# A change to a kernel

A Trainium2 kernel in Tile for eight cores. Each change is traced through the code before it is run; then its result is given, and at the end why.

## The inputs

From the reference program:

~~~python
kernel_name = 'mk_prb_d1_jaxref_r4_27c7b6'
~~~

The reference program's inputs, by name, type and shape, before any split over the cores:

~~~text
L0_attn_x: bfloat16 [4, 1024, 256]
L0_attn_W: bfloat16 [512, 256]
L0_ffn_Wq: bfloat16 [256, 256]
L0_ffn_Wk_c: bfloat16 [256, 64]
L0_ffn_Wv_c: bfloat16 [256, 64]
L0_ffn_Wk: bfloat16 [64, 256]
L0_ffn_Wv: bfloat16 [64, 256]
L0_ffn_Wo: bfloat16 [256, 256]
L0_ffn_W_shared_in: bfloat16 [256, 1024]
L0_ffn_W_shared_out: bfloat16 [512, 256]
L0_ffn_W1_shared: bfloat16 [256, 1024]
L0_ffn_W2_experts: bfloat16 [8, 512, 256]
L0_ffn_Wg_gate: bfloat16 [256, 2]
L0_ffn_We_gate: bfloat16 [256, 8]
L0_ffn_group_bias: bfloat16 [2]
L0_ffn_expert_bias: bfloat16 [8]
L0_ffn_norm1_w: bfloat16 [256]
L0_ffn_norm2_w: bfloat16 [256]
~~~

## The kernel

This version passes the check below. Lines that stand in the diff are not repeated here, as marked.

~~~python
import numpy as np
import concourse.bass as bass
import concourse.tile as tile
from concourse import mybir
BF = mybir.dt.bfloat16
HF = mybir.dt.float16
F32 = mybir.dt.float32
ALU = mybir.AluOpType
ACTF = mybir.ActivationFunctionType
AX = mybir.AxisListType
SHIFT2 = 30.0
def input_shard_spec():
    return {"L0_attn_x": (("core_a", "core_b"), None, None)}
def _tables():
    inv = 1.0 / 10000.0 ** (np.arange(0, 16, 2, dtype=np.float64) / 16)
    pos = np.arange(1024, dtype=np.float64)
    ang = pos[:, None] * inv[None, :]
    sin, cos = np.sin(ang), np.cos(ang)
    c16 = np.repeat(cos, 2, axis=1).T
    sgn = np.where(np.arange(16) % 2 == 0, -1.0, 1.0)[:, None]
    s16 = np.repeat(sin, 2, axis=1).T * sgn
    tk, tq = [], []
    for h in range(2):
        own = np.concatenate([np.arange(128) + 128 * (2 * i + h) for i in range(4)])
        oth = np.concatenate([np.arange(128) + 128 * (2 * i + 1 - h) for i in range(4)])
        order = np.concatenate([own, oth])
        t = np.concatenate([c16[:, order], s16[:, order]], 0)
        tk.append(np.tile(t, (4, 1)))
        cq = np.tile(c16[:, own], (8, 1)) * 0.25
        sq = np.tile(s16[:, own], (8, 1)) * 0.25
        tq.append(np.stack([cq, sq], 1))
    tk = np.stack(tk).astype(np.float16)
    tq = np.stack(tq).astype(np.float16)
    k = np.arange(128)
    tri = (k[:, None] <= k[None, :]).astype(np.float16)
    msk = np.stack([np.stack([tri, np.full((128, 128), float(h))], 1) for h in range(2)]).astype(np.float16)
    return tk, tq, msk
def kernel(tc, ins, outs):
    nc = tc.nc
    out = outs[0]
    I = {k.replace("L0_", ""): v for k, v in ins.items()}
    tk_np, tq_np, msk_np = _tables()
    d_tk = nc.inline_tensor(tk_np, name="tabk")
    d_tq = nc.inline_tensor(tq_np, name="tabq")
    d_msk = nc.inline_tensor(msk_np, name="maskd")
# ... lines 46 to 62 stand in the diff
        x = I["attn_x"][0].rearrange("(i t p) d -> t p i d", t=2, p=128)
# ... lines 64 to 115 stand in the diff
        kd = wkab[0:64, :, 1, :].rearrange("p h (e t) -> p h e t", t=2)
        nc.vector.tensor_copy(kd[:, :, :, 0], wk_s[:, :, :, 1])
        nc.vector.tensor_copy(kd[:, :, :, 1], wk_s[:, :, :, 0])
        wqa = cst.tile([128, 32, 2, 16], BF, name="wqa")
        wqb = cst.tile([128, 32, 2, 16], BF, name="wqb")
        wq_v = wq_n[:].rearrange("p k (h e) -> p (k h) e", e=16)
        wq_s = wq_n[:].rearrange("p k (h e t) -> p (k h) e t", e=8, t=2)
        for dup in range(2):
            nc.gpsimd.tensor_copy(wqa[:, :, dup, :], wq_v)
            qd = wqb[:, :, dup, :].rearrange("p h (e t) -> p h e t", t=2)
            nc.gpsimd.tensor_copy(qd[:, :, :, 0], wq_s[:, :, :, 1])
            nc.gpsimd.tensor_copy(qd[:, :, :, 1], wq_s[:, :, :, 0])
# ... lines 128 to 139 stand in the diff
            nc.gpsimd.tensor_tensor(o, t[:], mh[:, 0:n], op=ALU.pow)
        xn = cst.tile([128, 8, 256], HF, name="xn")
# ... lines 142 to 406 stand in the diff
~~~

## The check

Each version is built for the chip and then run in the instruction-level simulator with its race detector on. The run must end, and the outputs must be finite and agree with the reference within bounds. A version can fail by a data race, a semaphore race, a deadlock, NaN or inf, wrong values, a read of memory that it has not written, or a refusal by the build. The simulator fills memory that was never written with NaN and refuses most reads of bytes that still belong to an earlier tile. Tile gives a tile its slot at its first write; tiles of one tag take their slots in the order in which the code first writes them, while other ready work may be reordered; a deadlock over slots is found when the kernel is built.

## Change 1, to the kernel above

~~~diff
--- before.py
+++ after.py
@@ -46,17 +46,28 @@
     d_idh = nc.inline_tensor(np.eye(128, dtype=np.float16), name="ident16")
     d_idf = nc.inline_tensor(np.eye(128, dtype=np.float32), name="ident32")
     tl = (np.arange(4)[None, :] < np.arange(4)[:, None]).astype(np.float32)
-    d_tl = nc.inline_tensor(np.broadcast_to(tl.reshape(1, 16), (128, 16)).copy(), name="trilow")
+    d_tl = nc.inline_tensor(np.broadcast_to(tl.reshape(1, 1, 16), (128, 2, 16)).copy(), name="trilow")
     from contextlib import ExitStack
     with ExitStack() as es:
         cst = es.enter_context(tc.sbuf_pool(name="cst", bufs=1))
         work = es.enter_context(tc.sbuf_pool(name="work", bufs=2))
-        pp = es.enter_context(tc.sbuf_pool(name="pp", bufs=4))
-        ps_sc = es.enter_context(tc.psum_pool(name="ps_sc", bufs=2))
-        ps_pv = es.enter_context(tc.psum_pool(name="ps_pv", bufs=1))
-        ps_mm = es.enter_context(tc.psum_pool(name="ps_mm", bufs=3))
+        pp = es.enter_context(tc.sbuf_pool(name="pp", bufs=7))
+        ps = es.enter_context(tc.psum_pool(name="ps", bufs=1))
+        uid = [0]
+        def bank(b, shape, dt, nm, nb=1):
+            uid[0] += 1
+            return ps.tile(shape, dt, offset=2048 * b, name=f"{nm}_{uid[0]}")
+        free_banks = [7, 6, 5, 4, 3, 2, 1, 0]
+        rot = [0]
         def mm_tile(shape, dt=F32, nm="mm"):
-            return ps_mm.tile(shape, dt, tag="mm", name=nm)
+            b = free_banks[rot[0] % len(free_banks)]
+            rot[0] += 1
+            return bank(b, shape, dt, nm)
+        sc_rot = [0]
+        def sc_tile():
+            b = 2 * (sc_rot[0] % 3)
+            sc_rot[0] += 1
+            return bank(b, [128, 2, 512], F32, "sc")
         pid = nc.sync.partition_id()
         h = nc.sync.snap(pid % 2, min_val=0, max_val=1)
         ho = nc.sync.snap(1 - h, min_val=0, max_val=1)
@@ -64,52 +75,63 @@
         x_all = cst.tile([128, 8, 256], BF, name="x_all")
         nc.sync.dma_start(out=x_all[:, 0:4, :], in_=x[bass.ds(h, 1)].squeeze(0))
         nc.sync.dma_start(out=x_all[:, 4:8, :], in_=x[bass.ds(ho, 1)].squeeze(0))
+        kp = lambda a: a.rearrange("(k p) c -> p k c", p=128)
         idh = cst.tile([128, 128], HF, name="idh")
         nc.scalar.dma_start(out=idh[:], in_=d_idh[:, :])
         wkvc = cst.tile([128, 2, 128], BF, name="wkvc")
-        nc.scalar.dma_start(out=wkvc[:, :, 0:64], in_=I["ffn_Wk_c"][:, :].rearrange("(k p) c -> p k c", p=128))
-        nc.scalar.dma_start(out=wkvc[:, :, 64:128], in_=I["ffn_Wv_c"][:, :].rearrange("(k p) c -> p k c", p=128))
+        nc.scalar.dma_start(out=wkvc[:, :, 0:64], in_=kp(I["ffn_Wk_c"][:, :]))
+        nc.scalar.dma_start(out=wkvc[:, :, 64:128], in_=kp(I["ffn_Wv_c"][:, :]))
         wk_n = cst.tile([64, 256], BF, name="wk_n")
         nc.scalar.dma_start(out=wk_n[:], in_=I["ffn_Wk"][:, :])
         wq_n = cst.tile([128, 2, 256], BF, name="wq_n")
-        nc.scalar.dma_start(out=wq_n[:], in_=I["ffn_Wq"][:, :].rearrange("(k p) c -> p k c", p=128))
-        wv = cst.tile([128, 256], BF, name="wv")
-        nc.gpsimd.memset(wv[0:64, :], 0.0)
-        nc.gpsimd.dma_start(out=wv[64:128, :], in_=I["ffn_Wv"][:, :])
+        nc.scalar.dma_start(out=wq_n[:], in_=kp(I["ffn_Wq"][:, :]))
         tk = cst.tile([128, 1024], HF, name="tk")
         nc.sync.dma_start(out=tk[:], in_=d_tk[bass.ds(h, 1), :, :].squeeze(0))
         tq = cst.tile([128, 2, 512], HF, name="tq")
         nc.sync.dma_start(out=tq[:], in_=d_tq[bass.ds(h, 1), :, :, :].squeeze(0))
+        wv = cst.tile([128, 256], BF, name="wv")
+        nc.vector.memset(wv[0:64, :], 0.0)
+        nc.scalar.dma_start(out=wv[64:128, :], in_=I["ffn_Wv"][:, :])
         msk = cst.tile([128, 2, 128], HF, name="msk")
         nc.sync.dma_start(out=msk[:], in_=d_msk[bass.ds(h, 1), :, :, :].squeeze(0))
         idf = cst.tile([128, 128], F32, name="idf")
-        nc.gpsimd.dma_start(out=idf[:], in_=d_idf[:, :])
+        nc.sync.dma_start(out=idf[:], in_=d_idf[:, :])
         w_at = cst.tile([128, 4, 256], BF, name="w_at")
-        nc.gpsimd.dma_start(out=w_at[:], in_=I["attn_W"][:, :].rearrange("(k p) c -> p k c", p=128))
+        nc.sync.dma_start(out=w_at[:], in_=kp(I["attn_W"][:, :]))
         wo = cst.tile([128, 2, 256], BF, name="wo")
-        nc.gpsimd.dma_start(out=wo[:], in_=I["ffn_Wo"][:, :].rearrange("(k p) c -> p k c", p=128))
+        nc.sync.dma_start(out=wo[:], in_=kp(I["ffn_Wo"][:, :]))
         n1 = cst.tile([128, 256], BF, name="n1")
-        nc.gpsimd.dma_start(out=n1[:], in_=I["ffn_norm1_w"][:].partition_broadcast(128))
+        nc.sync.dma_start(out=n1[:], in_=I["ffn_norm1_w"][:].partition_broadcast(128))
         n2 = cst.tile([128, 256], BF, name="n2")
-        nc.gpsimd.dma_start(out=n2[:], in_=I["ffn_norm2_w"][:].partition_broadcast(128))
+        nc.sync.dma_start(out=n2[:], in_=I["ffn_norm2_w"][:].partition_broadcast(128))
         gw = cst.tile([128, 2, 10], BF, name="gw")
-        nc.gpsimd.dma_start(out=gw[:, :, 0:2], in_=I["ffn_Wg_gate"][:, :].rearrange("(k p) c -> p k c", p=128))
-        nc.gpsimd.dma_start(out=gw[:, :, 2:10], in_=I["ffn_We_gate"][:, :].rearrange("(k p) c -> p k c", p=128))
+        nc.sync.dma_start(out=gw[:, :, 0:2], in_=kp(I["ffn_Wg_gate"][:, :]))
+        nc.sync.dma_start(out=gw[:, :, 2:10], in_=kp(I["ffn_We_gate"][:, :]))
         gb = cst.tile([128, 10], BF, name="gb")
-        nc.gpsimd.dma_start(out=gb[:, 0:2], in_=I["ffn_group_bias"][:].partition_broadcast(128))
-        nc.gpsimd.dma_start(out=gb[:, 2:10], in_=I["ffn_expert_bias"][:].partition_broadcast(128))
-        trl = cst.tile([128, 16], F32, name="trl")
-        nc.gpsimd.dma_start(out=trl[:], in_=d_tl[:, :])
+        nc.sync.dma_start(out=gb[:, 0:2], in_=I["ffn_group_bias"][:].partition_broadcast(128))
+        nc.sync.dma_start(out=gb[:, 2:10], in_=I["ffn_expert_bias"][:].partition_broadcast(128))
+        trl = cst.tile([128, 2, 16], F32, name="trl")
+        nc.sync.dma_start(out=trl[:], in_=d_tl[:, :, :])
         win = cst.tile([128, 2, 2, 1024], BF, name="win")
-        nc.sync.dma_start(out=win[:, :, 0, :], in_=I["ffn_W_shared_in"][:, :].rearrange("(k p) c -> p k c", p=128))
-        nc.sync.dma_start(out=win[:, :, 1, :], in_=I["ffn_W1_shared"][:, :].rearrange("(k p) c -> p k c", p=128))
+        nc.sync.dma_start(out=win[:, :, 0, :], in_=kp(I["ffn_W_shared_in"][:, :]))
+        nc.sync.dma_start(out=win[:, :, 1, :], in_=kp(I["ffn_W1_shared"][:, :]))
         wso = cst.tile([128, 4, 256], BF, name="wso")
-        nc.sync.dma_start(out=wso[:], in_=I["ffn_W_shared_out"][:, :].rearrange("(k p) c -> p k c", p=128))
+        nc.sync.dma_start(out=wso[:], in_=kp(I["ffn_W_shared_out"][:, :]))
         w2 = cst.tile([128, 4, 8, 256], BF, name="w2")
         for e in range(8):
-            nc.sync.dma_start(out=w2[:, :, e, :], in_=I["ffn_W2_experts"][e].rearrange("(k p) c -> p k c", p=128))
+            nc.sync.dma_start(out=w2[:, :, e, :], in_=kp(I["ffn_W2_experts"][e]))
+        V = cst.tile([128, 8, 16, 32], HF, name="V")
+        nc.gpsimd.memset(V[:, :, :, 16:32].rearrange("p s h e -> p (s h) e"), 1.0)
+        mh = cst.tile([128, 4], F32, name="mh")
+        nc.gpsimd.memset(mh[:], -0.5)
+        sh_neg = cst.tile([128, 1], F32, name="sh_neg")
+        nc.vector.memset(sh_neg[:], -SHIFT2)
+        onesb = cst.tile([128, 1], BF, name="onesb")
+        nc.vector.memset(onesb[:], 1.0)
+        idb = cst.tile([128, 128], BF, name="idb")
+        nc.vector.tensor_copy(idb[:], idh[:])
         wkab = cst.tile([128, 16, 2, 16], BF, name="wkab")
-        nc.gpsimd.memset(wkab[64:128], 0.0)
+        nc.vector.memset(wkab[64:128], 0.0)
         wk_v = wk_n[:].rearrange("p (h e) -> p h e", e=16)
         wk_s = wk_n[:].rearrange("p (h e t) -> p h e t", e=8, t=2)
         nc.vector.tensor_copy(wkab[0:64, :, 0, :], wk_v)
@@ -128,12 +150,6 @@
         wqa_f = wqa[:].rearrange("p (k h) t e -> p k (h t e)", k=2)
         wqb_f = wqb[:].rearrange("p (k h) t e -> p k (h t e)", k=2)
         wkab_f = wkab[:].rearrange("p h t e -> p (h t e)")
-        n1s = cst.tile([128, 256], F32, name="n1s")
-        nc.gpsimd.tensor_scalar(n1s[:], n1[:], 16.0, None, op0=ALU.mult)
-        n2s = cst.tile([128, 256], F32, name="n2s")
-        nc.gpsimd.tensor_scalar(n2s[:], n2[:], 16.0, None, op0=ALU.mult)
-        mh = cst.tile([128, 4], F32, name="mh")
-        nc.gpsimd.memset(mh[:], -0.5)
         def rsqrt(o, i, eps, n):
             t = work.tile([128, n], F32, name=f"rt{n}")
             nc.gpsimd.tensor_scalar(t[:], i, eps, None, op0=ALU.add)
@@ -142,265 +158,347 @@
         xnT = cst.tile([128, 2, 1024], HF, name="xnT")
         mv = cst.tile([128, 8, 2], F32, name="mv")
         rs = cst.tile([128, 8], F32, name="rs")
+        nb = cst.tile([128, 8], F32, name="nb")
         for g in range(2):
+            sl = slice(4 * g, 4 * g + 4)
             for s in range(4 * g, 4 * g + 4):
                 st = work.tile([128, 6], F32, name="st")
                 nc.vector.bn_stats(st[:], x_all[:, s, :])
                 nc.vector.bn_aggr(mv[:, s, :], st[:])
-            rsqrt(rs[:, 4 * g:4 * g + 4], mv[:, 4 * g:4 * g + 4, 1], 1e-5, 4)
+            rsqrt(rs[:, sl], mv[:, sl, 1], 1e-5, 4)
+        for g in range(2):
+            sl = slice(4 * g, 4 * g + 4)
+            nc.vector.scalar_tensor_tensor(nb[:, sl], mv[:, sl, 0], -1.0, rs[:, sl], op0=ALU.mult, op1=ALU.mult)
             for s in range(4 * g, 4 * g + 4):
-                nc.vector.tensor_scalar(xn[:, s, :], x_all[:, s, :], mv[:, s, 0:1], rs[:, s:s + 1], op0=ALU.subtract, op1=ALU.mult)
+                if s % 2 == 0:
+                    nc.vector.tensor_scalar(xn[:, s, :], x_all[:, s, :], mv[:, s, 0:1], rs[:, s:s + 1], op0=ALU.subtract, op1=ALU.mult)
+                else:
+                    nc.scalar.activation(xn[:, s, :], x_all[:, s, :], ACTF.Identity, bias=nb[:, s:s + 1], scale=rs[:, s:s + 1])
             for k in range(2):
                 tp = mm_tile([128, 4, 128], HF, "tp")
                 for j in range(4):
                     nc.tensor.transpose(tp[:, j, :], xn[:, 4 * g + j, k * 128:(k + 1) * 128], idh[:])
-                nc.vector.tensor_copy(xnT[:, k, 512 * g:512 * g + 512], tp[:].rearrange("p a b -> p (a b)"))
+                dst = xnT[:, k, 512 * g:512 * g + 512]
+                if k == 0:
+                    nc.vector.tensor_copy(dst, tp[:].rearrange("p a b -> p (a b)"))
+                else:
+                    nc.scalar.copy(dst, tp[:].rearrange("p a b -> p (a b)"))
         kvcT = cst.tile([128, 1024], HF, name="kvcT")
         for g in range(2):
             p = mm_tile([128, 512], F32, "kvp")
             for k in range(2):
                 nc.tensor.matmul(p[:], lhsT=wkvc[:, k, :], rhs=xnT[:, k, 512 * g:512 * g + 512], start=(k == 0), stop=(k == 1))
-            nc.vector.tensor_copy(kvcT[:, 512 * g:512 * g + 512], p[:])
+            if g == 0:
+                nc.vector.tensor_copy(kvcT[:, 512 * g:512 * g + 512], p[:])
+            else:
+                nc.scalar.copy(kvcT[:, 512 * g:512 * g + 512], p[:])
         kT = [cst.tile([128, 1024], HF, name=f"kT{c}") for c in range(4)]
         qT = [cst.tile([128, 512], HF, name=f"qT{c}") for c in range(4)]
-        V = cst.tile([128, 8, 16, 32], HF, name="V")
-        nc.gpsimd.memset(V[:], 1.0)
-        def kproj(c):
-            for g in range(2):
-                p = mm_tile([128, 512], F32, "kp")
-                nc.tensor.matmul(p[:], lhsT=wkab_f[:, c * 128:(c + 1) * 128], rhs=kvcT[:, 512 * g:512 * g + 512], start=True, stop=True)
-                nc.vector.tensor_mul(kT[c][:, 512 * g:512 * g + 512], p[:], tk[:, 512 * g:512 * g + 512])
-        def qproj(c):
-            u = []
-            for i, wf in enumerate((wqa_f, wqb_f)):
-                p = mm_tile([128, 512], F32, "qp")
-                for k in range(2):
-                    nc.tensor.matmul(p[:], lhsT=wf[:, k, c * 128:(c + 1) * 128], rhs=xnT[:, k, 0:512], start=(k == 0), stop=(k == 1))
-                t = work.tile([128, 512], F32, name=f"qr{i}")
-                nc.vector.tensor_mul(t[:], p[:], tq[:, i, :])
-                u.append(t)
-            nc.gpsimd.tensor_add(qT[c][:], u[0][:], u[1][:])
-        def vproj():
-            for s2 in range(4):
-                p = mm_tile([128, 2, 256], F32, "vp")
-                for j in range(2):
-                    s = 2 * s2 + j
-                    nc.tensor.matmul(p[:, j, :], lhsT=kvcT[:, s * 128:(s + 1) * 128], rhs=wv[:], start=True, stop=True)
-                nc.vector.tensor_copy(
-                    V[:, 2 * s2:2 * s2 + 2, :, 0:16].rearrange("p s h e -> p (s h) e"),
-                    p[:].rearrange("p s (h e) -> p (s h) e", e=16))
+        def kproj(c, g):
+            p = mm_tile([128, 512], F32, "kp")
+            nc.tensor.matmul(p[:], lhsT=wkab_f[:, c * 128:(c + 1) * 128], rhs=kvcT[:, 512 * g:512 * g + 512], start=True, stop=True)
+            nc.vector.tensor_mul(kT[c][:, 512 * g:512 * g + 512], p[:], tk[:, 512 * g:512 * g + 512])
+        qu = {}
+        def qproj(c, i):
+            wf = (wqa_f, wqb_f)[i]
+            p = mm_tile([128, 512], F32, "qp")
+            for k in range(2):
+                nc.tensor.matmul(p[:], lhsT=wf[:, k, c * 128:(c + 1) * 128], rhs=xnT[:, k, 0:512], start=(k == 0), stop=(k == 1))
+            t = work.tile([128, 512], F32, name=f"qr{i}")
+            nc.vector.tensor_mul(t[:], p[:], tq[:, i, :])
+            qu[c, i] = t
+            if i == 1:
+                (nc.vector if c == 0 else nc.gpsimd).tensor_add(qT[c][:], qu[c, 0][:], t[:])
+        def vproj(s2, eng):
+            p = mm_tile([128, 2, 256], F32, "vp")
+            for j in range(2):
+                s = 2 * s2 + j
+                nc.tensor.matmul(p[:, j, :], lhsT=kvcT[:, s * 128:(s + 1) * 128], rhs=wv[:], start=True, stop=True)
+            o = V[:, 2 * s2:2 * s2 + 2, :, 0:16].rearrange("p s h e -> p (s h) e")
+            i = p[:].rearrange("p s (h e) -> p (s h) e", e=16)
+            if eng == 0:
+                nc.vector.tensor_copy(o, i)
+            else:
+                nc.scalar.copy(o, i)
         lchk = cst.tile([128, 4, 17], F32, name="lchk")
-        sh_neg = cst.tile([128, 1], F32, name="sh_neg")
-        nc.vector.memset(sh_neg[:], -SHIFT2)
-        def attn_chunk(c, q0, N, o_sb):
-            nk = 512 // N
-            pv = ps_pv.tile([128, 512], F32, name="pv")
-            for kk in range(8 // nk):
-                for jp in range(2):
-                    sc = ps_sc.tile([128, 2, 512], F32, tag="sc", name="sc")
-                    for u in range(nk):
-                        s = kk * nk + u
-                        for jj in range(2):
-                            r = 32 * (2 * jp + jj)
-                            nc.tensor.matmul(sc[:, jj, u * N:(u + 1) * N],
-                                             lhsT=kT[c][r:r + 32, s * 128:(s + 1) * 128],
-                                             rhs=qT[c][r:r + 32, q0:q0 + N], start=True, stop=True,
-                                             tile_position=(r, 0))
-                    P = pp.tile([128, 2, 512], BF, name="P")
-                    nc.scalar.activation(P[:], sc[:], ACTF.Exp, bias=sh_neg[:])
-                    for u in range(nk):
-                        s = kk * nk + u
-                        for jj in range(2):
-                            j = 2 * jp + jj
-                            nc.tensor.matmul(pv[32 * j:32 * j + 32, 0:N], lhsT=V[:, s, 4 * c + j, :],
-                                             rhs=P[:, jj, u * N:(u + 1) * N], start=(s == 0), stop=(s == 7),
-                                             tile_position=(0, 32 * j))
-            nc.vector.tensor_copy(o_sb[:, c, 0:N], pv[:, 0:N])
+        n1s = cst.tile([128, 256], F32, name="n1s")
+        n2s = cst.tile([128, 256], F32, name="n2s")
         base = cst.tile([128, 4, 256], F32, name="base")
         w1T = cst.tile([128, 2, 256], BF, name="w1T")
-        onesb = cst.tile([128, 1], BF, name="onesb")
-        nc.vector.memset(onesb[:], 1.0)
-        idb = cst.tile([128, 128], BF, name="idb")
-        nc.vector.tensor_copy(idb[:], idh[:])
-        def attn1():
-            GT = cst.tile([128, 2, 512], HF, name="GT")
+        GT = cst.tile([128, 2, 512], HF, name="GT")
+        oT1 = cst.tile([128, 2, 512], BF, name="oT1")
+        P1 = [cst.tile([128, 2, (4 - j) * 128], BF, name=f"P1_{j}") for j in range(4)]
+        res = cst.tile([128, 4, 256], BF, name="res")
+        def a1_g(m):
+            p = mm_tile([128, 512], F32, "gp")
+            for k in range(2):
+                nc.tensor.matmul(p[:], lhsT=w_at[:, k, m * 128:(m + 1) * 128], rhs=xnT[:, k, 0:512], start=(k == 0), stop=(k == 1))
+            nc.vector.tensor_copy(GT[:, m, :], p[:])
+        def a1_w():
+            tp = mm_tile([128, 2, 2, 128], BF, "wtp")
             for m in range(2):
-                p = mm_tile([128, 512], F32, "gp")
+                for e in range(2):
+                    nc.tensor.transpose(tp[:, m, e, :], w_at[:, 2 + e, m * 128:(m + 1) * 128], idb[:])
+            nc.vector.tensor_copy(w1T[:], tp[:].rearrange("p m a b -> p m (a b)"))
+        def a1_s(j):
+            N = (4 - j) * 128
+            sc = sc_tile()
+            for o in range(2):
+                s = j + 4 * o
                 for k in range(2):
-                    nc.tensor.matmul(p[:], lhsT=w_at[:, k, m * 128:(m + 1) * 128], rhs=xnT[:, k, 0:512], start=(k == 0), stop=(k == 1))
-                nc.vector.tensor_copy(GT[:, m, :], p[:])
+                    nc.tensor.matmul(sc[:, o, 0:N], lhsT=xnT[:, k, s * 128:(s + 1) * 128], rhs=GT[:, k, j * 128:512], start=(k == 0), stop=(k == 1))
+            nc.scalar.activation(P1[j][:], sc[:, :, 0:N], ACTF.Exp)
+            nc.gpsimd.tensor_mul(P1[j][:, :, 0:128], P1[j][:, :, 0:128], msk[:])
+        def a1_o(m):
+            p = mm_tile([128, 512], F32, "op")
+            for j in range(4):
+                for o in range(2):
+                    nc.tensor.matmul(p[:, j * 128:512], lhsT=xn[:, j + 4 * o, m * 128:(m + 1) * 128], rhs=P1[j][:, o, :],
+                                     start=(j == 0 and o == 0), stop=(j == 3 and o == 1))
+            nc.vector.tensor_copy(oT1[:, m, :], p[:])
+        def a1_f(i):
+            p = mm_tile([128, 512], F32, "lp")
+            for j in range(i + 1):
+                for o in range(2):
+                    nc.tensor.matmul(p[:, 256:257], lhsT=P1[j][:, o, (i - j) * 128:(i - j + 1) * 128], rhs=onesb[:],
+                                     start=(j == 0 and o == 0), stop=(j == i and o == 1))
             for m in range(2):
-                tp = mm_tile([128, 2, 128], BF, "wtp")
-                for e in range(2):
-                    nc.tensor.transpose(tp[:, e, :], w_at[:, 2 + e, m * 128:(m + 1) * 128], idb[:])
-                nc.vector.tensor_copy(w1T[:, m, :], tp[:].rearrange("p a b -> p (a b)"))
-            P1 = []
-            for j in range(4):
-                N = (4 - j) * 128
-                sc = ps_sc.tile([128, 2, 512], F32, tag="sc", name="sc1")
-                for o in range(2):
-                    s = j + 4 * o
+                nc.tensor.matmul(p[:, 0:256], lhsT=oT1[:, m, i * 128:(i + 1) * 128], rhs=w1T[:, m, :], start=(m == 0), stop=(m == 1))
+            nc.vector.tensor_copy(lchk[:, i, 16:17], p[:, 256:257])
+            li = work.tile([128, 1], F32, name="li")
+            nc.vector.reciprocal(li[:], lchk[:, i, 16:17])
+            nc.vector.scalar_tensor_tensor(base[:, i, :], p[:, 0:256], li[:], xn[:, i, :], op0=ALU.mult, op1=ALU.add)
+            nc.gpsimd.tensor_add(base[:, i, :], base[:, i, :], x_all[:, i, :])
+        ob = {}
+        pvt = {}
+        Ps = {}
+        def s_batch(n):
+            b, r = divmod(n, 8)
+            c, kk = divmod(r, 2)
+            scs = [sc_tile(), sc_tile()]
+            for u in range(4):
+                s = kk * 4 + u
+                for j in range(4):
+                    nc.tensor.matmul(scs[j // 2][:, j % 2, u * 128:(u + 1) * 128],
+                                     lhsT=kT[c][32 * j:32 * j + 32, s * 128:(s + 1) * 128],
+                                     rhs=qT[c][32 * j:32 * j + 32, b * 128:(b + 1) * 128], start=True, stop=True,
+                                     tile_position=(32 * j, 0))
+            for jp in range(2):
+                P = pp.tile([128, 2, 512], BF, name="P")
+                nc.scalar.activation(P[:], scs[jp][:], ACTF.Exp, bias=sh_neg[:])
+                Ps[n, jp] = P
+        def pv_batch(n):
+            b, r = divmod(n, 8)
+            c, kk = divmod(r, 2)
+            if r == 0:
+                pvt[b] = bank(6, [128, 4, 128], F32, "pv")
+            for u in range(4):
+                s = kk * 4 + u
+                for j in range(4):
+                    nc.tensor.matmul(pvt[b][32 * j:32 * j + 32, c, :], lhsT=V[:, s, 4 * c + j, :],
+                                     rhs=Ps[n, j // 2][:, j % 2, u * 128:(u + 1) * 128], start=(s == 0), stop=(s == 7),
+                                     tile_position=(0, 32 * j))
+            if r == 7:
+                ob[b] = work.tile([128, 4, 128], F32, name="ob")
+                nc.vector.tensor_copy(ob[b][:], pvt[b][:])
+        D = [dict() for _ in range(4)]
+        def t_pt(t):
+            d = D[t]
+            pt = mm_tile([128, 4, 128], F32, "pt")
+            for c in range(4):
+                nc.tensor.transpose(pt[:, c, :], ob[t][:, c, :], idf[:])
+            ov = pt[:].rearrange("p c (j e) -> p (c j) e", e=32)
+            nc.vector.tensor_copy(lchk[:, t, 0:16], ov[:, :, 16])
+            li = work.tile([128, 16], F32, name="li2")
+            nc.vector.reciprocal(li[:], lchk[:, t, 0:16])
+            d["on"] = work.tile([128, 256], HF, name="on")
+            nc.vector.tensor_mul(d["on"][:].rearrange("p (h e) -> p h e", e=16), ov[:, :, 0:16],
+                                 li[:].unsqueeze(2).to_broadcast([128, 16, 16]))
+        def t_tp(t):
+            d = D[t]
+            tp = mm_tile([128, 2, 128], HF, "tp2")
+            for k in range(2):
+                nc.tensor.transpose(tp[:, k, :], d["on"][:, k * 128:(k + 1) * 128], idh[:])
+            d["onT"] = work.tile([128, 2, 128], HF, name="onT")
+            nc.vector.tensor_copy(d["onT"][:], tp[:])
+        def t_sa(t):
+            d = D[t]
+            sa = mm_tile([128, 256], F32, "sa")
+            for k in range(2):
+                nc.tensor.matmul(sa[:], lhsT=d["onT"][:, k, :], rhs=wo[:, k, :], start=(k == 0), stop=(k == 1))
+            y = work.tile([128, 256], F32, name="y")
+            nc.vector.tensor_add(y[:], sa[:], xn[:, t, :])
+            ss = work.tile([128, 1], F32, name="ss")
+            sq = work.tile([128, 256], F32, name="sq")
+            nc.vector.scalar_tensor_tensor(sq[:], y[:], 1.0, y[:], op0=ALU.mult, op1=ALU.mult, accum_out=ss[:])
+            rr = work.tile([128, 1], F32, name="rr")
+            rsqrt(rr[:], ss[:], 256e-6, 1)
+            d["x1"] = work.tile([128, 256], HF, name="x1")
+            nc.vector.scalar_tensor_tensor(d["x1"][:], y[:], rr[:], n1s[:], op0=ALU.mult, op1=ALU.mult)
+        def t_xt(t):
+            d = D[t]
+            tp = mm_tile([128, 2, 128], HF, "tp3")
+            for k in range(2):
+                nc.tensor.transpose(tp[:, k, :], d["x1"][:, k * 128:(k + 1) * 128], idh[:])
+            d["x1T"] = work.tile([128, 2, 128], HF, name="x1T")
+            nc.vector.tensor_copy(d["x1T"][:], tp[:])
+        def t_gate(t):
+            d = D[t]
+            gp = mm_tile([128, 10], F32, "gp2")
+            for k in range(2):
+                nc.tensor.matmul(gp[:], lhsT=d["x1T"][:, k, :], rhs=gw[:, k, :], start=(k == 0), stop=(k == 1))
+            lg = work.tile([128, 10], F32, name="lg")
+            nc.vector.tensor_add(lg[:], gp[:], gb[:])
+            el = lg[:, 2:10].rearrange("p (g e) -> p g e", g=2)
+            mg = work.tile([128, 2], F32, name="mg")
+            nc.vector.tensor_reduce(mg[:], el, axis=AX.X, op=ALU.max)
+            ev = work.tile([128, 10], F32, name="ev")
+            evg = ev[:, 0:8].rearrange("p (g e) -> p g e", g=2)
+            nc.vector.tensor_sub(evg, el, mg[:].unsqueeze(2).to_broadcast([128, 2, 4]))
+            gd = work.tile([128, 2], F32, name="gd")
+            nc.gpsimd.tensor_sub(gd[:, 0:1], lg[:, 0:1], lg[:, 1:2])
+            nc.gpsimd.tensor_sub(gd[:, 1:2], lg[:, 1:2], lg[:, 0:1])
+            nc.vector.tensor_tensor(ev[:, 8:10], gd[:], gd[:, 0:2][:, ::-1], op=ALU.min) if False else None
+            nc.vector.tensor_scalar(ev[:, 8:10], gd[:], gd[:, 0:1], gd[:, 1:2], op0=ALU.min, op1=ALU.min)
+            ex = work.tile([128, 10], F32, name="ex")
+            nc.scalar.activation(ex[:], ev[:], ACTF.Exp)
+            exg = ex[:, 0:8].rearrange("p (g e) -> p g e", g=2)
+            es_ = work.tile([128, 2], F32, name="es_")
+            nc.vector.tensor_reduce(es_[:], exg, axis=AX.X, op=ALU.add)
+            dn = work.tile([128, 2], F32, name="dn")
+            nc.vector.scalar_tensor_tensor(dn[:], ex[:, 8:10], 1.0, es_[:], op0=ALU.add, op1=ALU.mult)
+            nc.vector.reciprocal(dn[:], dn[:])
+            gs = work.tile([128, 2], F32, name="gs")
+            nc.gpsimd.tensor_scalar(gs[:, 0:1], gd[:, 0:1], 0.0, None, op0=ALU.is_ge)
+            nc.gpsimd.tensor_scalar(gs[:, 1:2], gd[:, 1:2], 0.0, None, op0=ALU.is_gt)
+            gq = work.tile([128, 2], F32, name="gq")
+            nc.vector.scalar_tensor_tensor(gq[:], gs[:], 0.5, dn[:], op0=ALU.mult, op1=ALU.mult)
+            a = evg.unsqueeze(3).to_broadcast([128, 2, 4, 4])
+            b = evg.unsqueeze(2).to_broadcast([128, 2, 4, 4])
+            c1 = work.tile([128, 2, 4, 4], F32, name="c1")
+            c2 = work.tile([128, 2, 16], F32, name="c2")
+            nc.vector.tensor_tensor(c1[:], b, a, op=ALU.is_gt)
+            nc.vector.tensor_tensor(c2[:].rearrange("p g (a b) -> p g a b", a=4), b, a, op=ALU.is_equal)
+            nc.vector.tensor_mul(c2[:], c2[:], trl[:])
+            nc.vector.tensor_add(c1[:].rearrange("p g a b -> p g (a b)"), c1[:].rearrange("p g a b -> p g (a b)"), c2[:])
+            rk = work.tile([128, 8], F32, name="rk")
+            nc.vector.tensor_reduce(rk[:].rearrange("p (g e) -> p g e", g=2), c1[:], axis=AX.X, op=ALU.add)
+            we = work.tile([128, 8], F32, name="we")
+            nc.vector.scalar_tensor_tensor(we[:], rk[:], 1.5, ex[:, 0:8], op0=ALU.is_lt, op1=ALU.mult)
+            weg = we[:].rearrange("p (g e) -> p g e", g=2)
+            nc.vector.tensor_mul(weg, weg, gq[:].unsqueeze(2).to_broadcast([128, 2, 4]))
+            d["we"] = we
+        def t_in(t, m, i2):
+            d = D[t]
+            if "hT" not in d:
+                d["hT"] = work.tile([128, 2, 4, 128], HF, name="hT")
+            p = mm_tile([128, 2, 2, 128], F32, "hp")
+            for ii in range(2):
+                i = 2 * i2 + ii
+                for ab in range(2):
                     for k in range(2):
-                        nc.tensor.matmul(sc[:, o, 0:N], lhsT=xnT[:, k, s * 128:(s + 1) * 128], rhs=GT[:, k, j * 128:512], start=(k == 0), stop=(k == 1))
-                P = cst.tile([128, 2, N], BF, name=f"P1_{j}")
-                nc.scalar.activation(P[:], sc[:, :, 0:N], ACTF.Exp)
-                nc.vector.tensor_mul(P[:, :, 0:128], P[:, :, 0:128], msk[:])
-                P1.append(P)
-            oT = cst.tile([128, 2, 512], BF, name="oT")
+                        nc.tensor.matmul(p[:, ii, ab, :], lhsT=win[:, k, m, ab * 512 + i * 128: ab * 512 + (i + 1) * 128], rhs=d["x1T"][:, k, :],
+                                         start=(k == 0), stop=(k == 1))
+            th = work.tile([128, 2, 128], F32, name="th")
+            nc.scalar.activation(th[:], p[:, :, 0, :], ACTF.Tanh, scale=0.5)
+            nc.vector.scalar_tensor_tensor(th[:], th[:], 1.0, p[:, :, 0, :], op0=ALU.add, op1=ALU.mult)
+            nc.vector.tensor_mul(d["hT"][:, m, 2 * i2:2 * i2 + 2, :], th[:], p[:, :, 1, :])
+        def t_so(t):
+            d = D[t]
+            d["acc"] = work.tile([128, 256], F32, name="acc")
+            p = mm_tile([128, 256], F32, "so")
+            for i in range(4):
+                nc.tensor.matmul(p[:], lhsT=d["hT"][:, 0, i, :], rhs=wso[:, i, :], start=(i == 0), stop=(i == 3))
+            nc.vector.scalar_tensor_tensor(d["acc"][:], p[:], 0.5, d["x1"][:], op0=ALU.mult, op1=ALU.add)
+        def t_ex(t, e2):
+            d = D[t]
+            acc = d["acc"]
+            p = mm_tile([128, 2, 256], F32, "ep")
+            for i in range(4):
+                nc.tensor.matmul(p[:].rearrange("p a b -> p (a b)"), lhsT=d["hT"][:, 1, i, :],
+                                 rhs=w2[:, i, 2 * e2:2 * e2 + 2, :].rearrange("p a b -> p (a b)"), start=(i == 0), stop=(i == 3))
+            for e in range(2):
+                ee = 2 * e2 + e
+                nc.vector.scalar_tensor_tensor(acc[:], p[:, e, :], d["we"][:, ee:ee + 1], acc[:], op0=ALU.mult, op1=ALU.add)
+            if e2 == 3:
+                t_fin(t)
+        every = [cst.tile([128, 8, 256], BF, name=f"every{i}") for i in range(4)]
+        cc = es.enter_context(tc.collective(replica_groups=[list(range(8))], shared_outs=[e[:] for e in every], sems=4))
+        ov_out = out.rearrange("b (i h p) d -> i p b h d", h=2, p=128)
+        def t_fin(t):
+            acc = D[t]["acc"]
+            ss = work.tile([128, 1], F32, name="ss2")
+            sq = work.tile([128, 256], F32, name="sq2")
+            nc.vector.scalar_tensor_tensor(sq[:], acc[:], 1.0, acc[:], op0=ALU.mult, op1=ALU.mult, accum_out=ss[:])
+            rr = work.tile([128, 1], F32, name="rr2")
+            rsqrt(rr[:], ss[:], 256e-6, 1)
+            nc.vector.scalar_tensor_tensor(acc[:], acc[:], rr[:], n2s[:], op0=ALU.mult, op1=ALU.mult)
+            nc.vector.tensor_add(res[:, t, :], acc[:], base[:, t, :])
+            inc = cc.remote_dma_broadcast_einops(every[t][:], res[:, t, :], remote_sem=cc.sems[t], repeat="R p f -> S p R f")
+            cc.wait_inc(cc.sems[t], inc, acquire=[every[t][:]])
+            for b in range(4):
+                nc.sync.dma_start(out=ov_out[t, :, b], in_=every[t][:, 2 * b:2 * b + 2, :])
+        from functools import partial as F
+        with tc.manual_schedule(engines={mybir.EngineType.PE, mybir.EngineType.Activation}):
+            kproj(0, 0)
+            qproj(0, 0)
+            qproj(0, 1)
+            kproj(0, 1)
+            for s2 in range(4):
+                vproj(s2, s2 % 2)
+            nc.gpsimd.tensor_scalar(n1s[:], n1[:], 16.0, None, op0=ALU.mult)
+            nc.gpsimd.tensor_scalar(n2s[:], n2[:], 16.0, None, op0=ALU.mult)
+            free_banks[:] = [7]
+            experts = lambda t: [F(t_so, t)] + [F(t_ex, t, e) for e in range(4)]
+            stages = lambda t: {3: F(t_pt, t), 5: F(t_tp, t), 7: F(t_sa, t), 10: F(t_xt, t), 11: F(t_gate, t),
+                                12: F(t_in, t, 0, 0), 13: F(t_in, t, 0, 1), 14: F(t_in, t, 1, 0), 15: F(t_in, t, 1, 1)}
+            slots = {}
+            pj = lambda c: [F(kproj, c, 0), F(kproj, c, 1), F(qproj, c, 0), F(qproj, c, 1)]
+            pre = pj(1)
+            def pair(f, g):
+                f()
+                g()
+            slots[0, 0] = F(pair, pre[0], pre[2])
+            slots[0, 1] = F(pair, pre[1], pre[3])
+            for i, f in enumerate(pj(2) + pj(3) + [F(a1_g, 0), F(a1_g, 1), a1_w]):
+                slots[0, 2 + i] = f
+            extra = [[F(a1_s, 0), F(a1_s, 1), F(a1_s, 2), F(a1_s, 3), F(a1_o, 0), F(a1_o, 1), F(a1_f, 0)],
+                     experts(0) + [F(a1_f, 1), F(a1_f, 2)],
+                     experts(1) + [F(a1_f, 3)]]
+            for b in range(1, 4):
+                st = stages(b - 1)
+                for k, f in st.items():
+                    slots[b, k] = f
+                rest = [i for i in range(16) if i not in st]
+                for i, f in zip(rest, extra[b - 1]):
+                    slots[b, i] = f
+            s_batch(0)
+            for n in range(32):
+                b, r = divmod(n, 8)
+                if n < 31:
+                    s_batch(n + 1)
+                if (b, 2 * r) in slots:
+                    slots[b, 2 * r]()
+                if n >= 1:
+                    pv_batch(n - 1)
+                if (b, 2 * r + 1) in slots:
+                    slots[b, 2 * r + 1]()
+            pv_batch(31)
+            free_banks[:] = [7, 0, 1, 2, 3, 4, 5]
+            ex2 = experts(2)
+            t_pt(3)
+            ex2[0]()
+            t_tp(3)
+            ex2[1]()
+            t_sa(3)
+            ex2[2]()
+            ex2[3]()
+            t_xt(3)
+            t_gate(3)
             for m in range(2):
-                p = mm_tile([128, 512], F32, "op")
-                for j in range(4):
-                    for o in range(2):
-                        nc.tensor.matmul(p[:, j * 128:512], lhsT=xn[:, j + 4 * o, m * 128:(m + 1) * 128], rhs=P1[j][:, o, :],
-                                         start=(j == 0 and o == 0), stop=(j == 3 and o == 1))
-                nc.vector.tensor_copy(oT[:, m, :], p[:])
-            for i in range(4):
-                p = mm_tile([128, 512], F32, "lp")
-                for j in range(i + 1):
-                    for o in range(2):
-                        nc.tensor.matmul(p[:, 256:257], lhsT=P1[j][:, o, (i - j) * 128:(i - j + 1) * 128], rhs=onesb[:],
-                                         start=(j == 0 and o == 0), stop=(j == i and o == 1))
-                nc.vector.tensor_copy(lchk[:, i, 16:17], p[:, 256:257])
-                li = work.tile([128, 1], F32, name="li")
-                nc.vector.reciprocal(li[:], lchk[:, i, 16:17])
-                for m in range(2):
-                    nc.tensor.matmul(p[:, 0:256], lhsT=oT[:, m, i * 128:(i + 1) * 128], rhs=w1T[:, m, :], start=(m == 0), stop=(m == 1))
-                nc.vector.scalar_tensor_tensor(base[:, i, :], p[:, 0:256], li[:], xn[:, i, :], op0=ALU.mult, op1=ALU.add)
-                nc.gpsimd.tensor_add(base[:, i, :], base[:, i, :], x_all[:, i, :])
-        res = cst.tile([128, 4, 256], BF, name="res")
-        def post(tiles, o_sb):
-            T = len(tiles)
-            N = 128 * T
-            x1 = work.tile([128, T, 256], HF, name="x1")
-            x1T = work.tile([128, 2, N], HF, name="x1T")
-            for ti, t in enumerate(tiles):
-                pt = mm_tile([128, 4, 128], F32, "pt")
-                for c in range(4):
-                    nc.tensor.transpose(pt[:, c, :], o_sb[:, c, ti * 128:(ti + 1) * 128], idf[:])
-                ov = pt[:].rearrange("p c (j e) -> p (c j) e", e=32)
-                nc.vector.tensor_copy(lchk[:, t, 0:16], ov[:, :, 16])
-                li = work.tile([128, 16], F32, name="li2")
-                nc.vector.reciprocal(li[:], lchk[:, t, 0:16])
-                on = work.tile([128, 256], HF, name="on")
-                nc.vector.tensor_mul(on[:].rearrange("p (h e) -> p h e", e=16), ov[:, :, 0:16],
-                                     li[:].unsqueeze(2).to_broadcast([128, 16, 16]))
-                tp = mm_tile([128, 2, 128], HF, "tp2")
-                for k in range(2):
-                    nc.tensor.transpose(tp[:, k, :], on[:, k * 128:(k + 1) * 128], idh[:])
-                onT = work.tile([128, 2, 128], HF, name="onT")
-                nc.vector.tensor_copy(onT[:], tp[:])
-                sa = mm_tile([128, 256], F32, "sa")
-                for k in range(2):
-                    nc.tensor.matmul(sa[:], lhsT=onT[:, k, :], rhs=wo[:, k, :], start=(k == 0), stop=(k == 1))
-                y = work.tile([128, 256], F32, name="y")
-                nc.vector.tensor_add(y[:], sa[:], xn[:, t, :])
-                ss = work.tile([128, 1], F32, name="ss")
-                sq = work.tile([128, 256], F32, name="sq")
-                nc.vector.scalar_tensor_tensor(sq[:], y[:], 1.0, y[:], op0=ALU.mult, op1=ALU.mult, accum_out=ss[:])
-                rr = work.tile([128, 1], F32, name="rr")
-                rsqrt(rr[:], ss[:], 256e-6, 1)
-                nc.vector.scalar_tensor_tensor(x1[:, ti, :], y[:], rr[:], n1s[:], op0=ALU.mult, op1=ALU.mult)
-                tp = mm_tile([128, 2, 128], HF, "tp3")
-                for k in range(2):
-                    nc.tensor.transpose(tp[:, k, :], x1[:, ti, k * 128:(k + 1) * 128], idh[:])
-                nc.vector.tensor_copy(x1T[:, :, ti * 128:(ti + 1) * 128], tp[:])
-            gp = mm_tile([128, T, 10], F32, "gp2")
-            for ti in range(T):
-                for k in range(2):
-                    nc.tensor.matmul(gp[:, ti, :], lhsT=x1T[:, k, ti * 128:(ti + 1) * 128], rhs=gw[:, k, :], start=(k == 0), stop=(k == 1))
-            lg = work.tile([128, T, 10], F32, name="lg")
-            nc.vector.tensor_add(lg[:], gp[:], gb[:].unsqueeze(1).to_broadcast([128, T, 10]))
-            mg = work.tile([128, T, 2], F32, name="mg")
-            el = lg[:, :, 2:10].rearrange("p t (g e) -> p t g e", g=2)
-            nc.vector.tensor_reduce(mg[:], el, axis=AX.X, op=ALU.max)
-            ev = work.tile([128, T, 2, 4], F32, name="ev")
-            nc.vector.tensor_sub(ev[:], el, mg[:].unsqueeze(3).to_broadcast([128, T, 2, 4]))
-            gd = work.tile([128, T, 2], F32, name="gd")
-            nc.vector.tensor_sub(gd[:, :, 0], lg[:, :, 0], lg[:, :, 1])
-            nc.vector.tensor_sub(gd[:, :, 1], lg[:, :, 1], lg[:, :, 0])
-            gt = work.tile([128, T, 2], F32, name="gt")
-            nc.scalar.activation(gt[:], gd[:], ACTF.Tanh, scale=0.5)
-            ex = work.tile([128, T, 2, 4], F32, name="ex")
-            nc.scalar.activation(ex[:], ev[:], ACTF.Exp)
-            es_ = work.tile([128, T, 2], F32, name="es_")
-            nc.vector.tensor_reduce(es_[:], ex[:], axis=AX.X, op=ALU.add)
-            nc.vector.reciprocal(es_[:], es_[:])
-            gs = work.tile([128, T, 2], F32, name="gs")
-            nc.vector.tensor_scalar(gs[:, :, 0], gd[:, :, 0], 0.0, None, op0=ALU.is_ge)
-            nc.vector.tensor_scalar(gs[:, :, 1], gd[:, :, 1], 0.0, None, op0=ALU.is_gt)
-            gq = work.tile([128, T, 2], F32, name="gq")
-            nc.vector.scalar_tensor_tensor(gq[:], gt[:], 1.0, gs[:], op0=ALU.add, op1=ALU.mult)
-            nc.vector.scalar_tensor_tensor(gq[:], gq[:], 0.25, es_[:], op0=ALU.mult, op1=ALU.mult)
-            rk = work.tile([128, T, 2, 4], F32, name="rk")
-            for ti in range(T):
-                a = ev[:, ti].unsqueeze(3).to_broadcast([128, 2, 4, 4])
-                b = ev[:, ti].unsqueeze(2).to_broadcast([128, 2, 4, 4])
-                c1 = work.tile([128, 2, 4, 4], F32, name="c1")
-                c2 = work.tile([128, 2, 4, 4], F32, name="c2")
-                nc.vector.tensor_tensor(c1[:], b, a, op=ALU.is_gt)
-                nc.vector.tensor_tensor(c2[:], b, a, op=ALU.is_equal)
-                for g in range(2):
-                    nc.vector.tensor_mul(c2[:, g], c2[:, g], trl[:].rearrange("p (a b) -> p a b", a=4))
-                nc.vector.tensor_add(c1[:], c1[:], c2[:])
-                nc.vector.tensor_reduce(rk[:, ti], c1[:], axis=AX.X, op=ALU.add)
-            we = work.tile([128, T, 2, 4], F32, name="we")
-            nc.vector.scalar_tensor_tensor(we[:].rearrange("p t g e -> p (t g e)"), rk[:].rearrange("p t g e -> p (t g e)"), 1.5,
-                                           ex[:].rearrange("p t g e -> p (t g e)"), op0=ALU.is_lt, op1=ALU.mult)
-            nc.vector.tensor_mul(we[:], we[:], gq[:].unsqueeze(3).to_broadcast([128, T, 2, 4]))
-            hT = work.tile([128, 2, 4, N], HF, name="hT")
-            for m in range(2):
-                for i in range(4):
-                    p = mm_tile([128, 2, N], F32, "hp")
-                    for ab in range(2):
-                        for k in range(2):
-                            nc.tensor.matmul(p[:, ab, :], lhsT=win[:, k, m, ab * 512 + i * 128: ab * 512 + (i + 1) * 128], rhs=x1T[:, k, :],
-                                             start=(k == 0), stop=(k == 1))
-                    th = work.tile([128, N], F32, name="th")
-                    nc.scalar.activation(th[:], p[:, 0, :], ACTF.Tanh, scale=0.5)
-                    nc.vector.scalar_tensor_tensor(th[:], th[:], 1.0, p[:, 0, :], op0=ALU.add, op1=ALU.mult)
-                    nc.vector.tensor_mul(hT[:, m, i, :], th[:], p[:, 1, :])
-            for ti, t in enumerate(tiles):
-                acc = work.tile([128, 256], F32, name="acc")
-                p = mm_tile([128, 256], F32, "so")
-                for i in range(4):
-                    nc.tensor.matmul(p[:], lhsT=hT[:, 0, i, ti * 128:(ti + 1) * 128], rhs=wso[:, i, :], start=(i == 0), stop=(i == 3))
-                nc.vector.scalar_tensor_tensor(acc[:], p[:], 0.5, x1[:, ti, :], op0=ALU.mult, op1=ALU.add)
-                for e2 in range(4):
-                    p = mm_tile([128, 2, 256], F32, "ep")
-                    for i in range(4):
-                        nc.tensor.matmul(p[:].rearrange("p a b -> p (a b)"), lhsT=hT[:, 1, i, ti * 128:(ti + 1) * 128],
-                                         rhs=w2[:, i, 2 * e2:2 * e2 + 2, :].rearrange("p a b -> p (a b)"), start=(i == 0), stop=(i == 3))
-                    for e in range(2):
-                        ee = 2 * e2 + e
-                        nc.vector.scalar_tensor_tensor(acc[:], p[:, e, :], we[:, ti, ee // 4, ee % 4:ee % 4 + 1], acc[:], op0=ALU.mult, op1=ALU.add)
-                ss = work.tile([128, 1], F32, name="ss2")
-                sq = work.tile([128, 256], F32, name="sq2")
-                nc.vector.scalar_tensor_tensor(sq[:], acc[:], 1.0, acc[:], op0=ALU.mult, op1=ALU.mult, accum_out=ss[:])
-                rr = work.tile([128, 1], F32, name="rr2")
-                rsqrt(rr[:], ss[:], 256e-6, 1)
-                nc.vector.scalar_tensor_tensor(acc[:], acc[:], rr[:], n2s[:], op0=ALU.mult, op1=ALU.mult)
-                nc.vector.tensor_add(res[:, t, :], acc[:], base[:, t, :])
-        kproj(0)
-        qproj(0)
-        vproj()
-        oA = cst.tile([128, 4, 256], F32, name="oA")
-        oB = cst.tile([128, 4, 256], F32, name="oB")
-        for c in range(4):
-            attn_chunk(c, 0, 256, oA)
-            if c < 3:
-                kproj(c + 1)
-                qproj(c + 1)
-        attn1()
-        for c in range(4):
-            attn_chunk(c, 256, 256, oB)
-        post((0, 1), oA)
-        post((2, 3), oB)
-        every = cst.tile([128, 8, 4, 256], BF, name="every")
-        with tc.collective(replica_groups=[list(range(8))], shared_outs=[every[:]], sems=1) as cc:
-            (recv,) = cc.sems
-            inc = cc.remote_dma_broadcast_einops(every[:].rearrange("p r i d -> p r (i d)"), res[:].rearrange("p i d -> p (i d)"), remote_sem=recv, repeat="R p f -> S p R f")
-            cc.wait_inc(recv, inc, acquire=[every[:]])
-        ov = out.rearrange("b (i h p) d -> i p b h d", h=2, p=128)
-        for i in range(4):
-            for b in range(4):
-                nc.sync.dma_start(out=ov[i, :, b], in_=every[:, 2 * b:2 * b + 2, i, :])
+                for i2 in range(2):
+                    t_in(3, m, i2)
+                    if m == 0 and i2 == 0:
+                        ex2[4]()
+            for f in experts(3):
+                f()
~~~

### Trace

1. The hunks, in order.
   - Table `d_tl`/`trl`: now [128, 2, 16].
   - Pools: `pp` goes from 4 to 7 slots. Three PSUM pools become one, `ps`, with explicit bank offsets. `mm_tile` rotates over `free_banks`, and `sc_tile` over pairs 0-1, 2-3, 4-5.
   - Loads: moved between queues; `V`, `mh`, `sh_neg`, `onesb` and `idb` are set earlier.
   - Norm: new `nb`; odd slices go to ScalarE.
   - Attention and post: split into `s_batch`, `pv_batch`, `a1_*`, `t_*`, called from a slot table in a manual order for PE and Activation.
   - Gate: the tanh is replaced by an exp of `ev[:, 8:10]`.
   - Exchange: four `every{i}` tiles and four semaphores replace one of each.

2. Table. `tl.reshape(1, 1, 16)` broadcast to (128, 2, 16) repeats the 4×4 table per group. `c2` is [128, 2, 16] with last index 4a+b, so `tensor_mul(c2, c2, trl)` has equal shapes and the old values. Closed.

3. First-phase banks. Four `tp` and two `kvp` tiles take banks 7, 6, 5, 4, 3, 2. Inside the manual order `kproj(0,0)`, `qproj(0,0)`, `qproj(0,1)`, `kproj(0,1)` take 1, 0, 7, 6, and the `vproj` calls take 5, 4, 3, 2. Can a `vproj` tile seize bank 5 before the `tp` of g=1 is written and block it? PE reaches it after `kproj(0,1)`, which reads `kvcT[:, 512:1024]`, which needs that `tp`. No cycle.

4. Bank sizes. `sc` is 4096 bytes at offsets 0, 4096, 8192; `pv` is 2048 bytes in bank 6; `hp` is 2·2·128·4 = 2048 bytes. With `free_banks[:] = [7]` everything else uses bank 7, disjoint from `sc` and `pv`. No `mm_tile` in these helpers is held across the next: each evacuates its tile before returning, including `a1_f`, whose last reader is the `base` write. Afterwards banks 0-5 are reused; PE order puts that behind `pv_batch(31)`, which needs the last exps that read `sc`.

5. Does the score rotation or `pp` run out? At trip n, `s_batch(n+1)` adds two `P`, while those of n-1 and n may live: six of seven. Each `sc` reuse waits for an exp placed earlier on Activation, whose matmuls are earlier on PE. For n=0 there are four live, for n=15 six, and at n=31 no new batch is made. An `a1_s` takes one pair and is read by its own exp at once. Closed.

6. Accumulation. `pvt[b][32j.., c, :]` puts four c-groups into one bank per quadrant. The Trainium skill's PSUM page says a start clears the bits of the whole bank on the written quadrant, but not data. For c=0, s runs 0-7 over kk=0,1 before c=1 starts, so no group is open when cleared. In `a1_f`, column 256 finishes before columns 0:256 start. In `t_in`, each k pair is closed before the next. Values hold.

7. Row tiles in one bank? The same page warns that different row tiles writing one bank collide. `scs[j // 2][:, j % 2, ...]` gives row tile j a bank of its own: two tiles of two banks. The `pv` writes are column tiles on separate quadrants. No collision.

8. Projections before use. Slots 0,1 run chunk 1 at n=0; `s_batch(2)`, the first with c=1, is issued at n=1. Chunk 2 fills slots 2-5 (n=1,2), and `s_batch(4)` comes at n=3. Chunk 3 fills 6-9 (n=3,4), and `s_batch(6)` comes at n=5. `a1_g` and `a1_w` fill 10-12, ahead of `a1_s` at (1,0). The list has 11 entries, so slot 12 is the last. Every operand is produced first.

9. Post stages. `rest` is 0, 1, 2, 4, 6, 8, 9: seven places, against lists of 7, 7 and 6, so `zip` drops nothing. `ob[t]` is copied in `pv_batch(8t+7)`, run at trip 8t+8 between slots 0 and 1; `t_pt(t)` stands at slot 3. `a1_o` at (1,6) and (1,8) follows all four `a1_s`, and `a1_f(0)` at (1,9) follows both. `t_fin(0)` at (2,6) reads `base[0]`; `t_fin(1)` at (3,6) reads `base[1]` from (2,8). `a1_f(3)` at (3,8) precedes `t_fin(3)` in the tail. All written.

10. Two-slot `work` tags. `x1`, `hT` and `we` of t live from block t+1 to (t+2,6); the next tile's first writes are at (t+2,7), (t+2,11), (t+2,12). In the tail, `t_in(3,0,0)` takes the second `hT` while `ex2[4]` still needs `hT` of 2; tile 1's was freed at (3,6). `acc` of 3 starts after `ex2[4]`. `qr0` of chunk c is read in `qproj(c,1)` before chunk c+1's. Two slots suffice.

11. Norm. `nb` = -mean·rs and Identity gives rs·x + nb, equal to the VectorE branch. `mh` is set before `rsqrt` reads it. `V` is now set to one only in 16:32, yet `pv` reads 0:32; `vproj` fills 0:16 for all eight slices before `s_batch(0)`. `wv[0:64]` is still zeroed.

12. Gate. Does the exp form match? `min(gd, gd0, gd1)` is -|d|; `dn` = (1+e^-|d|)·es, inverted. The selected group formerly got 2·sigmoid(|d|)·0.25/es, and now gets 0.5·sigmoid(|d|)/es. Equal; exp's argument is at most 0, so it is finite. The line with `if False else None` never evaluates its reversed slice. `ev` is written in 0:8 and 8:10 before the exp. GpSimd touches only SBUF, as its PSUM ban requires.

13. Space. `pp` grows 6 KiB and two `ob` take 4 KiB, while `oA` and `oB` give back 8 KiB and most `work` tiles shrink by half. `every` stays 16 KiB. No growth to fear.

14. Exchange. Each t has its own tile `every[t]`, its own `cc.sems[t]`, and one send followed by `cc.wait_inc(..., acquire=[every[t][:]])`. Sends of t write only `every[t]` and raise `cc.sems[t]`, so a fast peer's t=1 data cannot count toward t=0. Every core sends t before waiting for t in the same program, so no core waits for a peer's later step. `res[:, t, :]` is written before its send, and other t are disjoint bytes. The pattern p f into p R f matches [128, 8, 256], and the output slices take pairs 2b, 2b+1 as before. Whether the collective context accepts a manual order inside it is decided inside the builder, which the code does not show.

15. Weighing. No fault was met. The riskiest new access is the explicit-bank PSUM reuse, with bank 7 shared by nearly everything; it is closed by `free_banks[:] = [7]` together with the PE order, in which each tile is evacuated without needing a later one. What remains uncertain is the builder's handling of the ordered region inside the collective. The forecast is a pass.

Verdict before the run: it passes the check (chance of passing: 80 in 100).

### Result

The version passed the check.

## Why change 1 passed

A near version read memory that it had not written, or went out of bounds:

~~~text
concourse.bass_interp.WorkerFailure: Worker process crashed during simulation: 1 (exit code 1), 2 (exit code 1), 3 (exit code 1), 4 (exit code 1), 5 (exit code 1), 6 (exit code 1), 7 (exit code 1), 8 (exit code 1)
Worker 1 raised RuntimeError: Attempt to read data for sbuf tensor qT1_267 (id: 55) accessed memory that's uninitialized
(The other workers' errors are in this exception's `raised`, and on stderr.)
~~~

From that version to this one:

~~~diff
--- before.py
+++ after.py
@@ -454,10 +454,13 @@
                                 12: F(t_in, t, 0, 0), 13: F(t_in, t, 0, 1), 14: F(t_in, t, 1, 0), 15: F(t_in, t, 1, 1)}
             slots = {}
-            b0 = []
-            for c in range(1, 4):
-                b0 += [F(kproj, c, 0), F(kproj, c, 1), F(qproj, c, 0), F(qproj, c, 1)]
-            b0 += [F(a1_g, 0), F(a1_g, 1), a1_w]
-            for i, f in enumerate(b0):
-                slots[0, i] = f
+            pj = lambda c: [F(kproj, c, 0), F(kproj, c, 1), F(qproj, c, 0), F(qproj, c, 1)]
+            pre = pj(1)
+            def pair(f, g):
+                f()
+                g()
+            slots[0, 0] = F(pair, pre[0], pre[2])
+            slots[0, 1] = F(pair, pre[1], pre[3])
+            for i, f in enumerate(pj(2) + pj(3) + [F(a1_g, 0), F(a1_g, 1), a1_w]):
+                slots[0, 2 + i] = f
             extra = [[F(a1_s, 0), F(a1_s, 1), F(a1_s, 2), F(a1_s, 3), F(a1_o, 0), F(a1_o, 1), F(a1_f, 0)],
                      experts(0) + [F(a1_f, 1), F(a1_f, 2)],
~~~

The place that the message names is the chunk-1 queries. `s_batch(n + 1)` stands first in each trip, so `s_batch(2)`, with `divmod(2, 2)` giving c=1, is issued at n=1 ahead of slots 2 and 3. It reads `qT[1]`, whose only writer is the `tensor_add` in `qproj(1, 1)`.

In the near version the flat list put `kproj(1, 0)` and `kproj(1, 1)` in slots 0 and 1, `qproj(1, 0)` in slot 2 and `qproj(1, 1)` in slot 3. Both keys came at n=0, but the query write came after `s_batch(2)` in the code. No earlier write existed to wait on, and the message names `qT1_267` as uninitialized. Chunks 2 and 3 had the same fault: `qproj(2, 1)` stood in slot 7 (n=3), after `s_batch(4)`, and `qproj(3, 1)` in slot 11 (n=5), after `s_batch(6)`.

Here `slots[0, 0] = F(pair, pre[0], pre[2])` and `slots[0, 1] = F(pair, pre[1], pre[3])` put all four chunk-1 projections at n=0. Chunk 2 then fills slots 2-5 (n=1, 2) before `s_batch(4)` at n=3, and chunk 3 fills slots 6-9 (n=3, 4) before `s_batch(6)` at n=5.

The deciding rule comes from the message and the check's text: a matmul's read of unwritten SBUF bytes, like that of `qT[1]` in `s_batch(2)`, is refused. The code's order makes the write come first.

The trace in hindsight. Step 8 decided it: it compared each chunk's slots with the trip that first reads them, and its numbers recount correctly. Step 10 gives `x1` too long a life: its last reader is `t_so(t)`, at (t+2,0) for t of 0 and 1, so the two slots suffice all the more. Step 13 is false in "most `work` tiles shrink by half": eleven do (`x1`, `x1T`, `lg`, `mg`, `gd`, `es_`, `gs`, `gq`, `rk`, `we`, `hT`), `ev` and `ex` go from 16 to 10 columns, and the larger number, such as `y`, `sq`, `acc`, `th` and `on`, keep their size. The build's acceptance settles the space question anyway. Step 14 left open whether the collective is accepted around the manual order; the pass settles that for the check, not for the chip (not run).

To carry over. When a slot table interleaves producers with a batch loop that issues one batch ahead, compare for every chunk the trip of its last writing slot with the trip that first issues its reader.
